# Start-up work rescheduled: the spread mask is built after the first normalisation on GpSimd, pool_set counts are renumbered, and ScalarE runs an early Exp

A Trainium2 kernel in raw Bass, reviewed for correctness before it was run.

## The reference

~~~python
import numpy as np
import jax
import jax.numpy as jnp
def _softmax(x, axis=-1):
    return jax.nn.softmax(x, axis=axis)
def _gelu(x):
    return jax.nn.gelu(x, approximate=True)
def _silu(x):
    return jax.nn.silu(x)
def _sigmoid(x):
    return jax.nn.sigmoid(x)
def _layernorm(x, axis=-1, eps=1e-05):
    m = jnp.mean(x, axis=axis, keepdims=True)
    v = jnp.var(x, axis=axis, keepdims=True)
    return (x - m) / jnp.sqrt(v + eps)
def _scatter_add(tgt, idx, src, axis=0):
    return tgt.at[idx].add(src)
def _segment_sum(src, seg, n):
    return jax.ops.segment_sum(src, seg, n)
kernel_name = 'mk_sandwich_d1_jaxref_r8_bac0d4'
def setup_inputs(seed: int=0):
    np.random.seed(seed)
    _w = jnp.asarray
    def _L0_attn_setup():
        import jax, jax.numpy as jnp
        import numpy as np
        import math
        B, L, D, H = (2, 256, 128, 16)
        def _log_sparse_mask(L):
            m = np.zeros((L, L), dtype=bool)
            for i in range(L):
                for k in range(int(math.log2(i + 1)) + 1):
                    j = i - 2 ** k
                    if j >= 0:
                        m[i, j] = True
                m[i, i] = True
            return m
        key = jax.random.key(seed)
        ks = jax.random.split(key, 9)
        s = 0.02
        return {'x': jax.random.normal(ks[0], (B, L, D), dtype=jnp.float32), 'Wq': jax.random.normal(ks[1], (D, D), dtype=jnp.float32) * s, 'bq': jnp.zeros((D,), dtype=jnp.float32), 'Wk': jax.random.normal(ks[2], (D, D), dtype=jnp.float32) * s, 'bk': jnp.zeros((D,), dtype=jnp.float32), 'Wv': jax.random.normal(ks[3], (D, D), dtype=jnp.float32) * s, 'bv': jnp.zeros((D,), dtype=jnp.float32), 'Wo': jax.random.normal(ks[4], (D, D), dtype=jnp.float32) * s, 'bo': jnp.zeros((D,), dtype=jnp.float32)}
    _L0_attn_in = _L0_attn_setup()
    def _L0_ffn_setup():
        import jax, jax.numpy as jnp
        import numpy as np
        import math
        BETA = 0.9
        THRESHOLD = 1.0
        NUM_STEPS = 5
        ALPHA = 2.0
        @jax.custom_vjp
        def spike_fn(u):
            return (u > 0).astype(u.dtype)
        def _spike_fwd(u):
            return (spike_fn(u), u)
        def _spike_bwd(u, g):
            s = jnp.pi / 2.0 * ALPHA * u
            return (g * (ALPHA / 2.0) / (1.0 + s * s),)
        spike_fn.defvjp(_spike_fwd, _spike_bwd)
        key = jax.random.key(seed)
        k1, k2, k3 = jax.random.split(key, 3)
        n_embd = 128
        x = jax.random.normal(k1, (4, 256, n_embd), dtype=jnp.float32)
        W_fc = jax.random.normal(k2, (4 * n_embd, n_embd), dtype=jnp.float32) / math.sqrt(n_embd)
        W_proj = jax.random.normal(k3, (n_embd, 4 * n_embd), dtype=jnp.float32) / math.sqrt(4 * n_embd)
        return {'x': x, 'W_fc': W_fc, 'W_proj': W_proj}
    _L0_ffn_in = _L0_ffn_setup()
    _d = {'L0_attn_x': _L0_attn_in['x'], 'L0_attn_Wq': _L0_attn_in['Wq'], 'L0_attn_bq': _L0_attn_in['bq'], 'L0_attn_Wk': _L0_attn_in['Wk'], 'L0_attn_bk': _L0_attn_in['bk'], 'L0_attn_Wv': _L0_attn_in['Wv'], 'L0_attn_bv': _L0_attn_in['bv'], 'L0_attn_Wo': _L0_attn_in['Wo'], 'L0_attn_bo': _L0_attn_in['bo'], 'L0_ffn_W_fc': _L0_ffn_in['W_fc'], 'L0_ffn_W_proj': _L0_ffn_in['W_proj']}
    _x0 = _d['L0_attn_x']
    _d['L0_attn_x'] = jax.random.normal(jax.random.fold_in(jax.random.key(seed), 1), (4, 1024, 128), dtype=_x0.dtype)
    del _x0
    return _d
def reference(L0_attn_x, L0_attn_Wq, L0_attn_bq, L0_attn_Wk, L0_attn_bk, L0_attn_Wv, L0_attn_bv, L0_attn_Wo, L0_attn_bo, L0_ffn_W_fc, L0_ffn_W_proj):
    def _L0_attn_ref(x, Wq, bq, Wk, bk, Wv, bv, Wo, bo):
        import jax, jax.numpy as jnp
        import numpy as np
        import math
        B, L, D, H = (2, 256, 128, 16)
        def _log_sparse_mask(L):
            m = np.zeros((L, L), dtype=bool)
            for i in range(L):
                for k in range(int(math.log2(i + 1)) + 1):
                    j = i - 2 ** k
                    if j >= 0:
                        m[i, j] = True
                m[i, i] = True
            return m
        Bx, Lx, Dx = x.shape
        dh = Dx // H
        scale = math.sqrt(dh)
        mask = jnp.asarray(_log_sparse_mask(Lx))
        q = (x @ Wq.T + bq).reshape(Bx, Lx, H, dh)
        k = (x @ Wk.T + bk).reshape(Bx, Lx, H, dh)
        v = (x @ Wv.T + bv).reshape(Bx, Lx, H, dh)
        raw = jnp.einsum('blhd,bmhd->bhlm', q, k)
        scores = jnp.where(mask, raw, 0.0) / scale
        attn = jax.nn.softmax(scores, axis=-1)
        out = jnp.einsum('bhlm,bmhd->blhd', attn, v).reshape(Bx, Lx, Dx)
        return out @ Wo.T + bo
    def _L0_ffn_ref(x, W_fc, W_proj):
        import jax, jax.numpy as jnp
        import numpy as np
        import math
        BETA = 0.9
        THRESHOLD = 1.0
        NUM_STEPS = 5
        ALPHA = 2.0
        @jax.custom_vjp
        def spike_fn(u):
            return (u > 0).astype(u.dtype)
        def _spike_fwd(u):
            return (spike_fn(u), u)
        def _spike_bwd(u, g):
            s = jnp.pi / 2.0 * ALPHA * u
            return (g * (ALPHA / 2.0) / (1.0 + s * s),)
        spike_fn.defvjp(_spike_fwd, _spike_bwd)
        h = jnp.square(jax.nn.relu(jnp.einsum('bsd,fd->bsf', x, W_fc)))
        y = jnp.einsum('bsf,df->bsd', h, W_proj)
        def step(mem, _):
            reset = jax.lax.stop_gradient(spike_fn(mem - THRESHOLD))
            mem_new = BETA * mem + y - reset * THRESHOLD
            spk = spike_fn(mem_new - THRESHOLD)
            return (mem_new, spk)
        mem0 = jnp.zeros_like(y)
        _, spks = jax.lax.scan(step, mem0, None, length=NUM_STEPS)
        return jnp.sum(spks, axis=0) / NUM_STEPS
    x = L0_attn_x
    x = x + _layernorm(_L0_attn_ref(_layernorm(x, axis=-1), L0_attn_Wq, L0_attn_bq, L0_attn_Wk, L0_attn_bk, L0_attn_Wv, L0_attn_bv, L0_attn_Wo, L0_attn_bo), axis=-1)
    x = x + _layernorm(_L0_ffn_ref(_layernorm(x, axis=-1), L0_ffn_W_fc, L0_ffn_W_proj), axis=-1)
    return x
_drawn_inputs = setup_inputs
def setup_inputs(seed=0):
    import zlib
    import numpy as np
    out = dict(_drawn_inputs(seed))
    spreads = {'L0_attn_bq': (0.0, 0.8),
     'L0_attn_bk': (0.0, 0.8),
     'L0_attn_bv': (0.0, 0.1),
     'L0_attn_bo': (0.0, 0.1)}
    factors = {'L0_attn_Wq': 8.0, 'L0_attn_Wk': 8.0}
    for name, (base, spread) in spreads.items():
        noise = np.random.default_rng([zlib.crc32(name.encode()), seed]).standard_normal(out[name].shape)
        drawn = base * np.exp(spread * noise) if base else spread * noise
        out[name] = jnp.asarray(drawn.astype(out[name].dtype))
    for name, factor in factors.items():
        out[name] = (out[name] * factor).astype(out[name].dtype)
    return out
~~~

## The kernel before

This version passed the check below.

~~~python
from contextlib import ExitStack
import numpy as np
import concourse.bass as bass
from concourse import mybir
F32 = mybir.dt.float32
F32R = mybir.dt.float32r
ALU = mybir.AluOpType
ACT = mybir.ActivationFunctionType
AX = mybir.AxisListType
BETA, THRESHOLD, STEPS = 0.9, 1.0, 5
EPS = 1e-5
P = 128
PE_ORDER = [
    ("values", 0, 0), ("attention", -1, 1), ("scores", 0, 0), ("scores", 0, 1), ("scores", 0, 2),
    ("turn ff", -1, 0), ("up", -1, 0), ("down", -1, 0), ("turn in", 1, 0), ("turn in", 1, 1),
    ("queries", 1, 0), ("keys", 1, 0), ("turn ff", -1, 1), ("up", -1, 1), ("down", -1, 1),
    ("spread", 0, 0), ("spread", 0, 1), ("attention", 0, 0)]
ACT_ORDER = [
    ("values", 0, 0), ("attention", -1, 1), ("norm mid", -1, 0), ("norm ff", -1, 0),
    ("norm mid", -1, 1), ("turned ff", -1, 0), ("hidden", -1, 0), ("exp", 0, 0),
    ("outputs", -1, 0), ("norm in", 1, 0), ("norm in", 1, 1), ("turned in", 1, 0),
    ("turned in", 1, 1), ("norm ff", -1, 1), ("queries, keys", 1, 0), ("turned ff", -1, 1),
    ("rounded", 0, 0), ("rounded", 0, 1), ("hidden", -1, 1), ("outputs", -1, 1), ("norm out", -1, 0),
    ("norm out", -1, 1), ("attention", 0, 0)]
DVE_ORDER = [
    ("products", 0, 0), ("moments mid", -1, 0), ("products", 0, 1), ("moments ff", -1, 0),
    ("products", 0, 2), ("moments mid", -1, 1), ("moments in", 1, 0), ("moments in", 1, 1),
    ("max and shift", 0, 0), ("moments ff", -1, 1), ("sum of v", 0, 0), ("inverse", 0, 0),
    ("spikes", -1, 0), ("moments out", -1, 0), ("rests", 0, 0), ("weights * v", 0, 0), ("spikes", -1, 1),
    ("moments out", -1, 1), ("weights * v", 0, 1)]
POOL_ORDER = [
    ("rsqrt mid", -1, 0), ("residual", -1, 0), ("rsqrt ff", -1, 0), ("rsqrt mid", -1, 1),
    ("residual", -1, 1), ("rsqrt in", 1, 0), ("rsqrt in", 1, 1), ("differences", 0, 0),
    ("rsqrt ff", -1, 1), ("normalise", 0, 0), ("rests", 0, 1), ("rsqrt out", -1, 0),
    ("final", -1, 0), ("merge", 0, 0), ("rsqrt out", -1, 1), ("final", -1, 1), ("merge", 0, 1)]
BANKS = {"values": 2, "queries": 2, "keys": 2, "turn in": 1, "turn ff": 1, "attention": 1,
         "up": 4, "down": 1}
X_ORDER = [(stage, lag, part, BANKS[stage]) for stage, lag, part in PE_ORDER if stage in BANKS]
def spikes_of(y):
    y = np.float32(y)
    mem, spikes = np.float32(0), 0
    for _ in range(STEPS):
        reset = np.float32(mem - np.float32(THRESHOLD) > 0)
        mem = np.float32(np.float32(np.float32(BETA) * mem) + y) - reset * np.float32(THRESHOLD)
        spikes += int(mem - np.float32(THRESHOLD) > 0)
    return spikes
def spike_thresholds():
    found = []
    for n in range(STEPS):
        low, high = np.float32(0), np.float32(2 * THRESHOLD)
        while np.nextafter(low, high) < high:
            middle = np.float32((low + high) / 2)
            if middle in (low, high):
                middle = np.nextafter(low, high)
            low, high = (middle, high) if spikes_of(middle) <= n else (low, middle)
        found.append(float(low))
    return found
def log_sparse_block(nc, x, wq_t, bq, wk_t, bk, wv_t, bv, wo_t, bo, wfc_t, wproj_t, out):
    B, L, D = x.shape
    H = 16
    HD = D // H
    FF = wfc_t.shape[1]
    FB = FF // P
    TB = L // P
    HALF = L // 2
    OFFSETS = [0] + [1 << k for k in range(L.bit_length() - 1)]
    NK = len(OFFSETS)
    SLOTS = NK + 1
    BASE = NK
    PAD = OFFSETS[-1]
    SCALE = 1.0 / float(np.sqrt(HD))
    GROUPS = [range(g, min(g + 4, NK)) for g in range(0, NK, 4)]
    PAIRS = [(k, k + 1) for k in range(0, NK - 1, 2)]
    THRESHOLDS = spike_thresholds()
    SPREADS = []
    for h in range(2):
        t0, t1 = h * TB // 2, (h + 1) * TB // 2
        SPREADS.append([(pair, t, 2) for pair in PAIRS for t in range(t0, t1, 2)]
                       + [((NK - 1,), t, 2) for t in range(t0, t1, 2) if t * P >= PAD]
                       + [((BASE,), t0, TB // 2)])
    NW = 3
    NX = 2
    S0, NS = len(SPREADS[0]), len(SPREADS[0]) + len(SPREADS[1])
    assert D == P and L == 1024 and NS % NW == 0 and SLOTS * P == 3 * 512
    x_rows = x.rearrange("b (i p) d -> b p i d", p=P)
    out_rows = out.rearrange("b (i p) d -> b p i d", p=P)
    ctx = ExitStack()
    with ctx:
        def sb(name, shape, dt=F32):
            return ctx.enter_context(nc.sbuf_tensor(name, shape, dt))
        def pb(name, shape, dt=F32):
            return ctx.enter_context(nc.psum_tensor(name, shape, dt))
        def sem(name):
            return ctx.enter_context(nc.semaphore(name))
        wq_sb, wk_sb, wv_sb, wo_sb = (sb(n, [P, D]) for n in ("wq_sb", "wk_sb", "wv_sb", "wo_sb"))
        wfc_sb = sb("wfc_sb", [P, FF])
        wproj_sb = sb("wproj_sb", [P, FB, D])
        bias_cols = sb("bias_cols", [P, 3])
        bo_row = sb("bo_row", [P, D])
        bo_hi, bo_lo = sb("bo_hi", [P, D], F32R), sb("bo_lo", [P, D], F32R)
        first_row = sb("first_row", [P, P])
        first_row_r = sb("first_row_r", [P, P], F32R)
        ident = sb("ident", [P, P])
        head_sum = sb("head_sum", [P, 2, 32])
        spread = sb("spread", [P, TB // 2, P])
        spread_r = sb("spread_r", [P, TB // 2, P], F32R)
        neg_half = sb("neg_half", [P, TB])
        x_all = sb("x_all", [P, B, TB, D])
        xn_in, xn_ff = sb("xn_in", [P, TB, D]), sb("xn_ff", [P, TB, D])
        xnT_in, xnT_ff = sb("xnT_in", [P, L]), sb("xnT_ff", [P, L])
        qT, kT = sb("qT", [P, L]), sb("kT", [P, L])
        vT = sb("vT", [P, PAD + L])
        v_parts = sb("v_parts", [P, 2])
        v_total = sb("v_total", [P, 1])
        qk = sb("qk", [P, NK, L])
        wv = sb("wv", [P, NK, L])
        s_max, s_sum, z_inv = sb("s_max", [P, P]), sb("s_sum", [P, P]), sb("z_inv", [P, P])
        es = sb("es", [P, SLOTS, P])
        wt = sb("wt", [P, SLOTS, P])
        wt_parts = sb("wt_parts", [P, 2, SLOTS, P], F32R)
        attn = sb("attn", [P, TB, D])
        hid = sb("hid", [P, FB, L])
        y_sb = sb("y_sb", [P, TB, D])
        spikes = sb("spikes", [P, TB, D])
        LN = ("in", "mid", "ff", "out")
        sums = {n: sb(f"sums_{n}", [P, TB, 6]) for n in LN}
        mom = {n: sb(f"mom_{n}", [P, TB, 2]) for n in LN}
        neg_mean = {n: sb(f"neg_mean_{n}", [P, TB]) for n in LN}
        var_eps = {n: sb(f"var_eps_{n}", [P, TB]) for n in LN}
        rstd = {n: sb(f"rstd_{n}", [P, TB]) for n in LN}
        shift = {n: sb(f"shift_{n}", [P, TB]) for n in LN}
        scores = pb("scores", [P, SLOTS, P])
        wbank = [pb(f"wbank{i}", [P, 512]) for i in range(NW)]
        xbank = [pb(f"xbank{i}", [P, 512]) for i in range(NX)]
        NG = len(GROUPS)
        MERGES = [(0, 2, 2), (4, 6, 4), (0, 4, 4), (0, 8, 5)]
        NM = len(MERGES)
        EARLY = [(wq_sb[:, :], wq_t), (wk_sb[:, :], wk_t), (bias_cols[:, 0:1], bq), (bias_cols[:, 1:2], bk),
                 (bias_cols[:, 2:3], bv), (wv_sb[:, :], wv_t), (wo_sb[:, :], wo_t)]
        def first(b):
            return isinstance(b, int) and b == 0
        def fill(stage, b, h=0):
            at = [(name, half) for name, _, half, _ in X_ORDER].index((stage, h))
            step = b - X_ORDER[at][1]
            def banks(it, upto):
                return sum(n for _, lag, _, n in X_ORDER[:upto] if 0 <= it + lag < B)
            if isinstance(step, int):
                return sum(banks(it, len(X_ORDER)) for it in range(-1, step)) + banks(step, at)
            whole = banks(1, len(X_ORDER))
            return (step - 1) * whole + sum(banks(it, len(X_ORDER)) for it in (-1, 0)) + banks(1, at)
        def fill_bank(stage, b, h=0):
            lag = next(lag for name, lag, half, _ in X_ORDER if (name, half) == (stage, h))
            return fill(stage, b if isinstance(b, int) else 1 + lag, h) % NX
        def run(engine, order, stages, constants=None):
            for it in range(-1, B + 1):
                if it == 0 and constants:
                    constants()
                for stage, lag, part in order:
                    if 0 <= it + lag < B:
                        stages[stage](it + lag, part)
        def per_slot(row):
            return row.unsqueeze(1).to_broadcast([P, NK, P])
        def rows_of(bank):
            return xbank[bank][:, :].rearrange("p (i d) -> p i d", d=D)
        def packed_rows(packed, h):
            return packed[h * P // 2:(h + 1) * P // 2, :, :]
        def rounded_rows(h):
            return wt_parts[h * P // 2:(h + 1) * P // 2, h, :, :]
        def rest_rows(h):
            return wt_parts[(1 - h) * P // 2:(2 - h) * P // 2, h, :, :]
        def half_rows(h):
            return slice(4 * h, 4 * h + 4)
        def two_offsets(tokens, step):
            partitions, run = tokens.ap
            return bass.AP(tensor=tokens.tensor, offset=tokens.offset,
                           ap=[list(partitions), [step, 2], list(run)])
        early_in, late_in, bo_in = sem("early_in"), sem("late_in"), sem("bo_in")
        x_first = [sem("x_first_0"), sem("x_first_1")]
        x_in, stored = sem("x_in"), sem("stored")
        pool_set, dve_set = sem("pool_set"), sem("dve_set")
        ln_sums = {n: sem(f"ln_sums_{n}") for n in LN}
        ln_mom = {n: sem(f"ln_mom_{n}") for n in LN}
        ln_var = {n: sem(f"ln_var_{n}") for n in LN}
        ln_rstd = {n: sem(f"ln_rstd_{n}") for n in LN}
        ln_shift = {n: sem(f"ln_shift_{n}") for n in LN}
        ln_done = {n: sem(f"ln_done_{n}") for n in LN}
        x_filled, x_emptied = sem("x_filled"), sem("x_emptied")
        hid_ready = sem("hid_ready")
        v_summed = sem("v_summed")
        qk_ready = sem("qk_ready")
        scores_ready = sem("scores_ready")
        max_ready, shifted, exp_ready = sem("max_ready"), sem("shifted"), sem("exp_ready")
        sum_ready, z_ready, inv_ready = sem("sum_ready"), sem("z_ready"), sem("inv_ready")
        diff_ready, wt_ready = sem("diff_ready"), sem("wt_ready")
        hi_ready = sem("hi_ready")
        lo_ready = [sem("lo_ready_0"), sem("lo_ready_1")]
        spread_ready = sem("spread_ready")
        wv_ready = sem("wv_ready")
        merged = sem("merged")
        x1_ready, out_ready = sem("x1_ready"), sem("out_ready")
        spike_step = sem("spike_step")
        block = ctx.enter_context(nc.Block())
        @block.sync
        def _(sp):
            for h in range(2):
                sp.dma_start(x_all[:, 0, half_rows(h), :], x_rows[0, :, half_rows(h), :])\
                    .then_inc(x_first[h], 16)
            sp.dma_start(wfc_sb[:, :], wfc_t).then_inc(late_in, 16)
            sp.dma_start(wproj_sb[:, :, :], wproj_t.rearrange("(f p) d -> p f d", p=P))\
                .then_inc(late_in, 16)
            sp.wait_ge(pool_set, 1)
            sp.dma_start(bo_row[0:1, :], bo).then_inc(bo_in, 16)
            for b in range(1, B):
                if b >= 2:
                    sp.wait_ge(x_in, 16 * (b - 1))
                sp.dma_start(x_all[:, b, :, :], x_rows[b, :, :, :]).then_inc(x_in, 16)
            for b in range(B):
                for h in range(2):
                    sp.wait_ge(out_ready, 2 * b + h + 1)
                    sp.dma_start(out_rows[b, :, half_rows(h), :], x_all[:, b, half_rows(h), :])\
                        .then_inc(stored, 16)
            sp.wait_ge(stored, 16 * 2 * B)
        @block.gpsimd
        def _(pool):
            g = nc.gpsimd
            g.memset(bo_row[:, :], 0.0).then_inc(pool_set, 1)
            g.memset(ident[:, :], 0.0)
            g.memset(first_row[:, :], 0.0)
            g.memset(head_sum[:, :, :], 1.0)
            g.memset(spread[:, :, :], 0.0)
            g.memset(neg_half[:, :], -0.5).then_inc(pool_set, 1)
            pool.wait_ge(pool_set, 2)
            g.affine_select(out=ident[:, :], in_=ident[:, :], compare_op=ALU.not_equal, fill=1.0,
                            base=0, pattern=[[-1, P]], channel_multiplier=1)
            g.affine_select(out=first_row[:, :], in_=first_row[:, :], compare_op=ALU.not_equal,
                            fill=1.0, base=0, pattern=[[0, P]], channel_multiplier=1)
            g.affine_select(out=head_sum[:, :, :], in_=head_sum[:, :, :], compare_op=ALU.is_ge,
                            fill=0.0, base=0, pattern=[[HD * H, 2], [-HD, 2 * H]],
                            channel_multiplier=1).then_inc(pool_set, 1)
            pool.wait_ge(pool_set, 3)
            g.affine_select(out=head_sum[:, :, :], in_=head_sum[:, :, :], compare_op=ALU.is_ge,
                            fill=0.0, base=HD - 1, pattern=[[-HD * H, 2], [HD, 2 * H]],
                            channel_multiplier=-1)
            for half in range(2):
                for t in range(TB // 2):
                    part = spread[:, t, :].rearrange("p (h d) -> p h d", d=HD)
                    last = g.affine_select(out=part, in_=part, compare_op=ALU.not_equal, fill=1.0,
                                           base=-H * t - half * P // 2, pattern=[[-1, H], [0, HD]],
                                           channel_multiplier=1)
                last.then_inc(pool_set, 1)
                pool.wait_ge(pool_set, 4 + half)
            def rsqrt(n, b, h):
                pool.wait_ge(ln_var[n], 2 * b + h + 1)
                if not first(b):
                    pool.wait_ge(ln_done[n], 2 * b + h - 1)
                r = half_rows(h)
                g.tensor_tensor(out=rstd[n][:, r], in0=var_eps[n][:, r], in1=neg_half[:, r],
                                op=ALU.pow).then_inc(ln_rstd[n], 1)
                pool.wait_ge(ln_rstd[n], 2 * b + h + 1)
                g.tensor_tensor(out=shift[n][:, r], in0=neg_mean[n][:, r], in1=rstd[n][:, r],
                                op=ALU.mult).then_inc(ln_shift[n], 1)
            def differences(b, h):
                pool.wait_ge(exp_ready, b + 1)
                if not first(b):
                    pool.wait_ge(lo_ready[0], b)
                    pool.wait_ge(lo_ready[1], b)
                g.tensor_tensor(out=wt[:, 0:NK, :], in0=es[:, 0:NK, :], in1=per_slot(es[:, BASE, :]),
                                op=ALU.subtract).then_inc(diff_ready, 1)
            def normalise(b, h):
                pool.wait_ge(inv_ready, b + 1)
                pool.wait_ge(diff_ready, b + 1)
                g.tensor_tensor(out=wt[:, BASE, :], in0=es[:, BASE, :], in1=z_inv[:, :], op=ALU.mult)
                g.tensor_tensor(out=wt[:, 0:NK, :], in0=wt[:, 0:NK, :], in1=per_slot(z_inv[:, :]),
                                op=ALU.mult).then_inc(wt_ready, 1)
            def low_parts(b, h):
                pool.wait_ge(hi_ready, 2 * b + h + 1)
                if not first(b):
                    pool.wait_ge(spread_ready, NS * (b - 1) + (NS if h else S0))
                g.tensor_tensor(out=rest_rows(h), in0=packed_rows(wt, h),
                                in1=rounded_rows(h).bitcast(F32),
                                op=ALU.subtract).then_inc(lo_ready[h], 1)
                pool.wait_ge(lo_ready[h], b + 1)
            def merge(b, h):
                tok = slice(h * HALF, (h + 1) * HALF)
                for n, (into, other, pairs) in enumerate(MERGES):
                    pool.wait_ge(wv_ready, NS * b + S0 * h + 2 * pairs)
                    if n >= 2:
                        pool.wait_ge(merged, NM * (2 * b + h) + n)
                    g.tensor_tensor(out=wv[:, into:into + 2, tok], in0=wv[:, into:into + 2, tok],
                                    in1=wv[:, other:other + 2, tok], op=ALU.add).then_inc(merged, 1)
            def residual(b, h):
                pool.wait_ge(ln_done["mid"], 2 * b + h + 1)
                r = half_rows(h)
                g.tensor_tensor(out=x_all[:, b, r, :], in0=x_all[:, b, r, :], in1=attn[:, r, :],
                                op=ALU.add).then_inc(x1_ready, 1)
            def final(b, h):
                pool.wait_ge(ln_done["out"], 2 * b + h + 1)
                r = half_rows(h)
                g.tensor_tensor(out=x_all[:, b, r, :], in0=x_all[:, b, r, :], in1=spikes[:, r, :],
                                op=ALU.add).then_inc(out_ready, 1)
            run(pool, POOL_ORDER, {
                "differences": differences, "normalise": normalise, "rests": low_parts,
                "merge": merge, "residual": residual, "final": final,
                "rsqrt in": lambda b, h: rsqrt("in", b, h), "rsqrt mid": lambda b, h: rsqrt("mid", b, h),
                "rsqrt ff": lambda b, h: rsqrt("ff", b, h), "rsqrt out": lambda b, h: rsqrt("out", b, h)})
        @block.scalar
        def _(act):
            s = nc.scalar
            def empty(stage, b, h, n, dst, func=ACT.Identity, **more):
                act.wait_ge(x_filled, fill(stage, b, h) + n + 1)
                bank = (fill_bank(stage, b, h) + n) % NX
                src = rows_of(bank) if len(dst.shape) == 3 else xbank[bank][:, :]
                s.activation(dst, src, func, **more).then_inc(x_emptied, 1)
            def norm(n, b, h, src, dst):
                act.wait_ge(ln_shift[n], 2 * b + h + 1)
                for i in range(4 * h, 4 * h + 4):
                    row = s.activation(dst[:, i, :], src[:, i, :], ACT.Identity,
                                       bias=shift[n][:, i:i + 1], scale=rstd[n][:, i:i + 1])
                row.then_inc(ln_done[n], 1)
            def norm_in(b, h):
                if not first(b):
                    act.wait_ge(x_filled, fill("turn in", b - 1, h) + 1)
                norm("in", b, h, x_all[:, b, :, :], xn_in)
            def norm_ff(b, h):
                if not first(b):
                    act.wait_ge(x_filled, fill("turn ff", b - 1, h) + 1)
                norm("ff", b, h, x_all[:, b, :, :], xn_ff)
            def turned_in(b, h):
                if not first(b):
                    act.wait_ge(x_filled, fill("values", b - 1) + 2)
                empty("turn in", b, h, 0, xnT_in[:, h * HALF:(h + 1) * HALF])
            def turned_ff(b, h):
                if not first(b):
                    act.wait_ge(x_filled, fill("up", b - 1, h) + FB)
                empty("turn ff", b, h, 0, xnT_ff[:, h * HALF:(h + 1) * HALF])
            def queries_keys(b, h):
                if first(b):
                    act.wait_ge(early_in, 16 * len(EARLY))
                if not first(b):
                    act.wait_ge(qk_ready, NG * b)
                for c, (stage, dst) in enumerate((("queries", qT), ("keys", kT))):
                    for n in range(2):
                        empty(stage, b, 0, n, dst[:, n * HALF:(n + 1) * HALF],
                              bias=bias_cols[:, c:c + 1])
            def values(b, h):
                if not first(b):
                    act.wait_ge(wv_ready, NS * b)
                for n in range(2):
                    empty("values", b, 0, n, vT[:, PAD + n * HALF:PAD + (n + 1) * HALF],
                          bias=bias_cols[:, 2:3], accum_out=v_parts[:, n:n + 1])
            def exponent(b, h):
                act.wait_ge(shifted, b + 1)
                s.activation(es[:, :, :], es[:, :, :], ACT.Exp, scale=SCALE).then_inc(exp_ready, 1)
            def high_parts(b, h):
                act.wait_ge(wt_ready, b + 1)
                if not first(b):
                    act.wait_ge(spread_ready, NS * (b - 1) + (NS if h else S0))
                s.activation(rounded_rows(h), packed_rows(wt, h), ACT.Identity).then_inc(hi_ready, 1)
            def attention_rows(b, h):
                if not first(b):
                    act.wait_ge(x1_ready, 2 * b + h - 1)
                empty("attention", b, h, 0, attn[:, half_rows(h), :])
            def hidden(b, h):
                if not first(b):
                    act.wait_ge(x_filled, fill("down", b - 1, h) + 1)
                part = [hid[:, f, h * HALF:(h + 1) * HALF] for f in range(FB)]
                for f in range(FB + 1):
                    if f < FB:
                        empty("up", b, h, f, part[f], ACT.Relu)
                    if f >= 1:
                        act.wait_ge(x_emptied, fill("up", b, h) + f)
                        s.activation(part[f - 1], part[f - 1], ACT.Square).then_inc(hid_ready, 1)
            def outputs(b, h):
                if not first(b):
                    act.wait_ge(spike_step, STEPS * (2 * b + h - 1))
                empty("down", b, h, 0, y_sb[:, half_rows(h), :])
            for dst, src in EARLY:
                act.dma_start(dst, src).then_inc(early_in, 16)
            run(act, ACT_ORDER, {
                "values": values, "queries, keys": queries_keys, "turned in": turned_in,
                "turned ff": turned_ff, "norm in": norm_in, "norm ff": norm_ff,
                "norm mid": lambda b, h: norm("mid", b, h, attn, attn),
                "norm out": lambda b, h: norm("out", b, h, spikes, spikes),
                "exp": exponent, "rounded": high_parts, "attention": attention_rows,
                "hidden": hidden, "outputs": outputs})
        @block.vector
        def _(dve):
            v = nc.vector
            def moments(n, b, h, src, eps):
                at, r = 2 * b + h + 1, half_rows(h)
                if not first(b):
                    dve.wait_ge(ln_mom[n], at - 2)
                for i in range(4 * h, 4 * h + 4):
                    last = v.bn_stats(sums[n][:, i, :], src[:, i, :])
                last.then_inc(ln_sums[n], 1)
                dve.wait_ge(ln_sums[n], at)
                if not first(b):
                    dve.wait_ge(ln_var[n], at - 2)
                for i in range(4 * h, 4 * h + 4):
                    last = v.bn_aggr(mom[n][:, i, :], sums[n][:, i, :])
                last.then_inc(ln_mom[n], 1)
                dve.wait_ge(ln_mom[n], at)
                if not first(b):
                    dve.wait_ge(ln_shift[n], at - 2)
                v.tensor_scalar(neg_mean[n][:, r], mom[n][:, r, 0], -1.0, None, ALU.mult)
                v.tensor_scalar(var_eps[n][:, r], mom[n][:, r, 1], eps, None, ALU.add)\
                    .then_inc(ln_var[n], 1)
            def products(b, g):
                if g == 0:
                    dve.wait_ge(x_emptied, fill("keys", b) + 2)
                if not first(b):
                    dve.wait_ge(scores_ready, NG * (b - 1) + g + 1)
                for k in GROUPS[g]:
                    o = OFFSETS[k]
                    last = v.tensor_tensor(out=qk[:, k, o:L], in0=qT[:, o:L], in1=kT[:, 0:L - o],
                                           op=ALU.mult)
                last.then_inc(qk_ready, 1)
            def shift_scores(b, h):
                dve.wait_ge(scores_ready, NG * b + NG)
                v.tensor_reduce(s_max[:, :], scores[:, :, :].rearrange("p k t -> p t k"), AX.X,
                                ALU.max).then_inc(max_ready, 1)
                dve.wait_ge(max_ready, b + 1)
                if not first(b):
                    dve.wait_ge(wt_ready, b)
                v.tensor_tensor(out=es[:, :, :], in0=scores[:, :, :],
                                in1=s_max[:, :].unsqueeze(1).to_broadcast([P, SLOTS, P]),
                                op=ALU.subtract).then_inc(shifted, 1)
            def inverse(b, h):
                dve.wait_ge(exp_ready, b + 1)
                v.tensor_reduce(s_sum[:, :], es[:, 0:NK, :].rearrange("p k t -> p t k"), AX.X,
                                ALU.add).then_inc(sum_ready, 1)
                dve.wait_ge(sum_ready, b + 1)
                v.scalar_tensor_tensor(out=s_sum[:, :], in0=es[:, BASE, :], scalar=float(L - NK),
                                       in1=s_sum[:, :], op0=ALU.mult, op1=ALU.add).then_inc(z_ready, 1)
                dve.wait_ge(z_ready, b + 1)
                if not first(b):
                    dve.wait_ge(wt_ready, b)
                v.reciprocal(z_inv[:, :], s_sum[:, :]).then_inc(inv_ready, 1)
            def low_parts(b, h):
                dve.wait_ge(hi_ready, 2 * b + h + 1)
                if not first(b):
                    dve.wait_ge(spread_ready, NS * (b - 1) + (NS if h else S0))
                v.tensor_tensor(out=rest_rows(h), in0=packed_rows(wt, h),
                                in1=rounded_rows(h).bitcast(F32),
                                op=ALU.subtract).then_inc(lo_ready[h], 1)
            def value_total(b, h):
                dve.wait_ge(x_emptied, fill("values", b) + 2)
                v.tensor_tensor(out=v_total[:, :], in0=v_parts[:, 0:1], in1=v_parts[:, 1:2],
                                op=ALU.add).then_inc(v_summed, 1)
            def weighted_values(b, h):
                dve.wait_ge(x_emptied, fill("values", b) + 2)
                if not first(b):
                    dve.wait_ge(x_filled, fill("attention", b - 1, h) + 1)
                done = NS * b + S0 * h
                for n, (slots, t0, blocks) in enumerate(SPREADS[h]):
                    dve.wait_ge(spread_ready, done + n + 1)
                    lo, hi = t0 * P, (t0 + blocks) * P
                    k, bank = slots[0], wbank[(S0 * h + n) % NW]
                    if len(slots) == 2:
                        back = vT[:, PAD + lo - OFFSETS[k]:PAD + hi - OFFSETS[k]]
                        both = two_offsets(back, OFFSETS[k] - OFFSETS[k + 1])
                        last = v.tensor_tensor(out=wv[:, k:k + 2, lo:hi],
                                               in0=bank[:, :].rearrange("p (k t) -> p k t", k=2),
                                               in1=both, op=ALU.mult)
                    elif k != BASE:
                        last = v.tensor_tensor(out=wv[:, k, lo:hi], in0=bank[:, 0:hi - lo],
                                               in1=vT[:, PAD + lo - OFFSETS[k]:PAD + hi - OFFSETS[k]],
                                               op=ALU.mult)
                    elif lo < PAD:
                        dve.wait_ge(v_summed, b + 1)
                        last = v.tensor_scalar(wv[:, NK - 1, lo:hi], bank[:, :], v_total[:, 0:1], None,
                                               ALU.mult)
                    else:
                        dve.wait_ge(wv_ready, done + n)
                        last = v.scalar_tensor_tensor(out=wv[:, NK - 1, lo:hi], in0=bank[:, :],
                                                      scalar=v_total[:, 0:1], in1=wv[:, NK - 1, lo:hi],
                                                      op0=ALU.mult, op1=ALU.add)
                    last.then_inc(wv_ready, 1)
            def count_spikes(b, h):
                if not first(b):
                    dve.wait_ge(out_ready, 2 * b + h - 1)
                dve.wait_ge(x_emptied, fill("down", b, h) + 1)
                y, c = y_sb[:, half_rows(h), :], spikes[:, half_rows(h), :]
                for n, threshold in enumerate(THRESHOLDS):
                    if n == 0:
                        last = v.tensor_scalar(c, y, threshold, None, ALU.is_gt)
                    else:
                        dve.wait_ge(spike_step, STEPS * (2 * b + h) + n)
                        last = v.scalar_tensor_tensor(out=c, in0=y, scalar=threshold, in1=c,
                                                      op0=ALU.is_gt, op1=ALU.add)
                    last.then_inc(spike_step, 1)
            def mid_moments(b, h):
                dve.wait_ge(x_emptied, fill("attention", b, h) + 1)
                moments("mid", b, h, attn, EPS)
            def ff_moments(b, h):
                dve.wait_ge(x1_ready, 2 * b + h + 1)
                moments("ff", b, h, x_all[:, b, :, :], EPS)
            def in_moments(b, h):
                if first(b):
                    dve.wait_ge(x_first[h], 16)
                else:
                    dve.wait_ge(x_in, 16 * b)
                moments("in", b, h, x_all[:, b, :, :], EPS)
            def out_moments(b, h):
                dve.wait_ge(spike_step, STEPS * (2 * b + h + 1))
                moments("out", b, h, spikes, EPS * STEPS ** 2)
            def constants():
                v.memset(vT[:, 0:PAD], 0.0)
                for k in range(1, NK):
                    v.memset(qk[:, k, 0:OFFSETS[k]], 0.0)
                v.memset(scores[:, BASE, :], 0.0).then_inc(dve_set, 1)
                dve.wait_ge(pool_set, 5)
                dve.wait_ge(bo_in, 16)
                v.tensor_copy(spread_r[:, :, :], spread[:, :, :])
                v.tensor_copy(first_row_r[:, :], first_row[:, :])
                v.tensor_copy(bo_hi[:, :], bo_row[:, :]).then_inc(dve_set, 1)
                dve.wait_ge(dve_set, 2)
                v.tensor_tensor(out=bo_lo[:, :], in0=bo_row[:, :], in1=bo_hi[:, :].bitcast(F32),
                                op=ALU.subtract).then_inc(dve_set, 1)
            run(dve, DVE_ORDER, {
                "products": products, "max and shift": shift_scores, "sum of v": value_total,
                "inverse": inverse, "rests": low_parts, "weights * v": weighted_values, "spikes": count_spikes,
                "moments in": in_moments, "moments mid": mid_moments, "moments ff": ff_moments,
                "moments out": out_moments}, constants)
        @block.tensor
        def _(pe):
            t = nc.tensor
            def bank_for(stage, b, h, n):
                at = fill(stage, b, h) + n - NX + 1
                if not isinstance(at, int) or at >= 1:
                    pe.wait_ge(x_emptied, at)
                return (fill_bank(stage, b, h) + n) % NX
            def turn(stage, norm, b, h, src):
                pe.wait_ge(ln_done[norm], 2 * b + h + 1)
                bank = xbank[bank_for(stage, b, h, 0)]
                for i in range(4):
                    last = t.transpose(bank[:, i * P:(i + 1) * P], src[:, 4 * h + i, :], ident[:, :])
                last.then_inc(x_filled, 1)
            def project(stage, w, b):
                if first(b):
                    pe.wait_ge(early_in, 16 * len(EARLY))
                pe.wait_ge(x_emptied, fill("turn in", b, 1) + 1)
                for n in range(2):
                    bank = xbank[bank_for(stage, b, 0, n)]
                    t.matmul(bank[:, :], w[:, :], xnT_in[:, n * HALF:(n + 1) * HALF], start=True,
                             stop=True).then_inc(x_filled, 1)
            def score(b, g):
                pe.wait_ge(qk_ready, NG * b + g + 1)
                if first(b):
                    pe.wait_ge(pool_set, 5)
                    pe.wait_ge(dve_set, 1)
                if not first(b) and g == 0:
                    pe.wait_ge(shifted, b)
                k0, k1 = GROUPS[g][0], GROUPS[g][-1] + 1
                for half in range(2):
                    for j in range(4):
                        tok = (2 * j + half) * P
                        last = t.matmul(scores[32 * j:32 * j + 32, k0:k1, :], head_sum[:, half, :],
                                        qk[:, k0:k1, tok:tok + P], start=half == 0, stop=half == 1)
                last.then_inc(scores_ready, 1)
            def spread_weights(b, h):
                pe.wait_ge(hi_ready, 2 * b + h + 1)
                pe.wait_ge(lo_ready[h], b + 1)
                if first(b):
                    pe.wait_ge(dve_set, 2)
                for i, (slots, t0, blocks) in enumerate(SPREADS[h]):
                    n = S0 * h + i
                    if not first(b) or n >= NW:
                        pe.wait_ge(wv_ready, NS * b + n - NW + 1)
                    ks = slice(slots[0], slots[-1] + 1)
                    bank = wbank[n % NW][:, 0:len(slots) * blocks * P]\
                        .rearrange("p (k t) -> p k t", k=len(slots))
                    for i in range(blocks):
                        last = t.matmul(bank[:, :, i * P:(i + 1) * P],
                                        spread_r[:, (t0 + i) % (TB // 2), :],
                                        wt_parts[:, h, ks, :], start=True, stop=True)
                    last.then_inc(spread_ready, 1)
            def attention_out(b, h):
                bank = bank_for("attention", b, h, 0)
                if first(b):
                    pe.wait_ge(dve_set, 3)
                for part, start in ((bo_hi, True), (bo_lo, False)):
                    t.matmul(rows_of(bank), first_row_r[:, :],
                             part[:, :].unsqueeze(1).to_broadcast([P, 4, D]), start=start, stop=False)
                pe.wait_ge(merged, NM * (2 * b + h + 1))
                pe.wait_ge(wv_ready, NS * b + (NS if h else S0))
                for i in range(4):
                    tok = (4 * h + i) * P
                    for k in (0, 1, NK - 1):
                        last = t.matmul(xbank[bank][:, i * P:(i + 1) * P], wv[:, k, tok:tok + P],
                                        wo_sb[:, :], start=False, stop=i == 3 and k == NK - 1)
                last.then_inc(x_filled, 1)
            def feed_forward_up(b, h):
                if first(b):
                    pe.wait_ge(late_in, 32)
                pe.wait_ge(x_emptied, fill("turn ff", b, h) + 1)
                for f in range(FB):
                    bank = xbank[bank_for("up", b, h, f)]
                    t.matmul(bank[:, :], wfc_sb[:, f * P:(f + 1) * P],
                             xnT_ff[:, h * HALF:(h + 1) * HALF], start=True, stop=True)\
                        .then_inc(x_filled, 1)
            def feed_forward_down(b, h):
                bank = xbank[bank_for("down", b, h, 0)]
                pe.wait_ge(hid_ready, FB * (2 * b + h + 1))
                for i in range(4):
                    tok = (4 * h + i) * P
                    for f in range(FB):
                        last = t.matmul(bank[:, i * P:(i + 1) * P], hid[:, f, tok:tok + P],
                                        wproj_sb[:, f, :], start=f == 0, stop=f == FB - 1)
                last.then_inc(x_filled, 1)
            pe.wait_ge(pool_set, 3)
            run(pe, PE_ORDER, {
                "values": lambda b, h: project("values", wv_sb, b),
                "queries": lambda b, h: project("queries", wq_sb, b),
                "keys": lambda b, h: project("keys", wk_sb, b),
                "turn in": lambda b, h: turn("turn in", "in", b, h, xn_in),
                "turn ff": lambda b, h: turn("turn ff", "ff", b, h, xn_ff),
                "scores": score, "spread": spread_weights, "attention": attention_out,
                "up": feed_forward_up, "down": feed_forward_down})
def kernel(L0_attn_x, L0_attn_Wq, L0_attn_bq, L0_attn_Wk, L0_attn_bk, L0_attn_Wv, L0_attn_bv,
           L0_attn_Wo, L0_attn_bo, L0_ffn_W_fc, L0_ffn_W_proj):
    import concourse.bacc as bacc
    from concourse.bass_utils import run_bass_kernel_spmd
    col = lambda a: np.asarray(a).reshape(-1, 1)
    laid = {
        "x": np.asarray(L0_attn_x),
        "wq_t": np.asarray(L0_attn_Wq).T, "bq": col(L0_attn_bq),
        "wk_t": np.asarray(L0_attn_Wk).T, "bk": col(L0_attn_bk),
        "wv_t": np.asarray(L0_attn_Wv).T, "bv": col(L0_attn_bv),
        "wo_t": np.asarray(L0_attn_Wo).T, "bo": np.asarray(L0_attn_bo).reshape(1, -1),
        "wfc_t": np.asarray(L0_ffn_W_fc).T, "wproj_t": np.asarray(L0_ffn_W_proj).T,
    }
    laid = {n: np.ascontiguousarray(a) for n, a in laid.items()}
    nc = bacc.Bacc("TRN2", target_bir_lowering=False, num_devices=1)
    args = [nc.dram_tensor(n, a.shape, F32, kind="ExternalInput").ap() for n, a in laid.items()]
    out = nc.dram_tensor("out", laid["x"].shape, F32, kind="ExternalOutput").ap()
    log_sparse_block(nc, *args, out)
    result = run_bass_kernel_spmd(nc, [laid], core_ids=[0])
    return result.results[0]["out"]
~~~

## The change

The change shortens the start of the kernel. The sixteen-head `spread` mask, not needed until the first weights are spread, moves out of GpSimd's preamble into a `constants()` step that runs at trip 0, so the first `rsqrt in` stages no longer queue behind eight `affine_select` instructions. The `pool_set` counts are renumbered so that TensorE's scores wait only for `head_sum` while VectorE waits for the finished mask. ScalarE also runs one small `Exp` into a new `warm` column, taking the activation-table load while the inputs are still arriving.

~~~diff
--- before.py
+++ after.py
@@ -104,8 +104,9 @@
         head_sum = sb("head_sum", [P, 2, 32])
         spread = sb("spread", [P, TB // 2, P])
         spread_r = sb("spread_r", [P, TB // 2, P], F32R)
         neg_half = sb("neg_half", [P, TB])
+        warm = sb("warm", [P, 1])
         x_all = sb("x_all", [P, B, TB, D])
         xn_in, xn_ff = sb("xn_in", [P, TB, D]), sb("xn_ff", [P, TB, D])
         xnT_in, xnT_ff = sb("xnT_in", [P, L]), sb("xnT_ff", [P, L])
         qT, kT = sb("qT", [P, L]), sb("kT", [P, L])
@@ -239,17 +240,9 @@
                             channel_multiplier=1).then_inc(pool_set, 1)
             pool.wait_ge(pool_set, 3)
             g.affine_select(out=head_sum[:, :, :], in_=head_sum[:, :, :], compare_op=ALU.is_ge,
                             fill=0.0, base=HD - 1, pattern=[[-HD * H, 2], [HD, 2 * H]],
-                            channel_multiplier=-1)
-            for half in range(2):
-                for t in range(TB // 2):
-                    part = spread[:, t, :].rearrange("p (h d) -> p h d", d=HD)
-                    last = g.affine_select(out=part, in_=part, compare_op=ALU.not_equal, fill=1.0,
-                                           base=-H * t - half * P // 2, pattern=[[-1, H], [0, HD]],
-                                           channel_multiplier=1)
-                last.then_inc(pool_set, 1)
-                pool.wait_ge(pool_set, 4 + half)
+                            channel_multiplier=-1).then_inc(pool_set, 1)
             def rsqrt(n, b, h):
                 pool.wait_ge(ln_var[n], 2 * b + h + 1)
                 if not first(b):
                     pool.wait_ge(ln_done[n], 2 * b + h - 1)
@@ -297,13 +290,22 @@
                 pool.wait_ge(ln_done["out"], 2 * b + h + 1)
                 r = half_rows(h)
                 g.tensor_tensor(out=x_all[:, b, r, :], in0=x_all[:, b, r, :], in1=spikes[:, r, :],
                                 op=ALU.add).then_inc(out_ready, 1)
+            def constants():
+                for half in range(2):
+                    for t in range(TB // 2):
+                        part = spread[:, t, :].rearrange("p (h d) -> p h d", d=HD)
+                        last = g.affine_select(out=part, in_=part, compare_op=ALU.not_equal, fill=1.0,
+                                               base=-H * t - half * P // 2, pattern=[[-1, H], [0, HD]],
+                                               channel_multiplier=1)
+                    last.then_inc(pool_set, 1)
+                    pool.wait_ge(pool_set, 5 + half)
             run(pool, POOL_ORDER, {
                 "differences": differences, "normalise": normalise, "rests": low_parts,
                 "merge": merge, "residual": residual, "final": final,
                 "rsqrt in": lambda b, h: rsqrt("in", b, h), "rsqrt mid": lambda b, h: rsqrt("mid", b, h),
-                "rsqrt ff": lambda b, h: rsqrt("ff", b, h), "rsqrt out": lambda b, h: rsqrt("out", b, h)})
+                "rsqrt ff": lambda b, h: rsqrt("ff", b, h), "rsqrt out": lambda b, h: rsqrt("out", b, h)}, constants)
         @block.scalar
         def _(act):
             s = nc.scalar
             def empty(stage, b, h, n, dst, func=ACT.Identity, **more):
@@ -373,8 +375,10 @@
             def outputs(b, h):
                 if not first(b):
                     act.wait_ge(spike_step, STEPS * (2 * b + h - 1))
                 empty("down", b, h, 0, y_sb[:, half_rows(h), :])
+            act.wait_ge(pool_set, 1)
+            s.activation(warm[:, :], bo_row[:, D - 1:D], ACT.Exp)
             for dst, src in EARLY:
                 act.dma_start(dst, src).then_inc(early_in, 16)
             run(act, ACT_ORDER, {
                 "values": values, "queries, keys": queries_keys, "turned in": turned_in,
@@ -508,9 +512,9 @@
                 v.memset(vT[:, 0:PAD], 0.0)
                 for k in range(1, NK):
                     v.memset(qk[:, k, 0:OFFSETS[k]], 0.0)
                 v.memset(scores[:, BASE, :], 0.0).then_inc(dve_set, 1)
-                dve.wait_ge(pool_set, 5)
+                dve.wait_ge(pool_set, 6)
                 dve.wait_ge(bo_in, 16)
                 v.tensor_copy(spread_r[:, :, :], spread[:, :, :])
                 v.tensor_copy(first_row_r[:, :], first_row[:, :])
                 v.tensor_copy(bo_hi[:, :], bo_row[:, :]).then_inc(dve_set, 1)
@@ -546,9 +550,9 @@
                              stop=True).then_inc(x_filled, 1)
             def score(b, g):
                 pe.wait_ge(qk_ready, NG * b + g + 1)
                 if first(b):
-                    pe.wait_ge(pool_set, 5)
+                    pe.wait_ge(pool_set, 4)
                     pe.wait_ge(dve_set, 1)
                 if not first(b) and g == 0:
                     pe.wait_ge(shifted, b)
                 k0, k1 = GROUPS[g][0], GROUPS[g][-1] + 1
~~~

## The check

The check is the build for the chip, then a run in the instruction-level simulator with its race detector on. The run must end, and the outputs must be finite and agree with the reference within bounds. The ways it can end:

A. it passes
B. a data race: two accesses to the same memory (SBUF, PSUM or DRAM) that nothing orders, a PSUM bank conflict among them
C. a semaphore race: a wait that different increments can meet, or an increment or clear that is not ordered with a wait and can change what the wait sees
D. deadlock or hang: instructions wait on each other for ever, whether the build finds the cycle, the simulator stops, or the run times out
E. NaN or inf turns up in an output or on the way
F. wrong values: finite, but they differ from the reference by more than the check allows
G. a read of memory that was never written or still holds another tile's data, or an access out of bounds
H. the build refuses the kernel: no space, an operand or instruction that the hardware rules do not allow, or a check of the builder such as low-precision accumulation
I. the chip stops the program with an error

## The review, before the run

**pool_set counts.** The increments are now:
- 1: memset of `bo_row`.
- 2: memset of `neg_half`.
- 3: first `head_sum` select.
- 4: second `head_sum` select.
- 5 and 6: the two halves of `spread`.

GpSimd waits for 2 and 3 as before, then `pool.wait_ge(pool_set, 5 + half)` gives 5 and 6. Nothing waits for 4 on GpSimd itself, but no later GpSimd instruction reads `head_sum`. The increments come from one engine in program order, as 1 and 2 already did.

**Readers of the constants.**
- `ident`: TensorE's opening `pe.wait_ge(pool_set, 3)` covers it, since its select precedes increment 3.
- `head_sum`: `pe.wait_ge(pool_set, 4)` covers the second select. Safe.
- `spread` and `first_row`: VectorE's `dve.wait_ge(pool_set, 6)` covers both. TensorE reads only the rounded copies, behind `dve_set` 2 or 3. Safe.
- `neg_half`: read by `rsqrt` after `pool.wait_ge(pool_set, 2)`. Safe.
- `spread` in place: its memset lies before increment 2. The second half's selects reread the first half's output only after the wait for 5. Safe.

**Deadlock.** `run` calls `constants()` at `it == 0`. At `it == -1` GpSimd does only `rsqrt in` for batch 0, which needs VectorE's `moments in` and, through it, `x_first`. VectorE issues those moments at its own `it == -1`, before its constants wait for 6. ScalarE's `norm in` needs only `ln_shift`. ScalarE's new wait for 1 is met by GpSimd's first instruction, so the `EARLY` loads are only slightly delayed. No cycle.

**The warm activation.** This place deserves the least trust:

`act.wait_ge(pool_set, 1)`
`s.activation(warm[:, :], bo_row[:, D - 1:D], ACT.Exp)`

The wait orders the read after `g.memset(bo_row[:, :], 0.0)`, so nothing uninitialised is read. But `bo_row` has a second writer on the sync queue:

`sp.wait_ge(pool_set, 1)`
`sp.dma_start(bo_row[0:1, :], bo).then_inc(bo_in, 16)`

The DMA writes partition 0, columns 0 to 127. With `D == P == 128` the activation reads column 127 on all 128 partitions. The two share partition 0, column 127, which is bytes 508 to 511 of that row.

Both sides wait for the same `pool_set` value 1 and for nothing of each other. ScalarE does not wait for `bo_in`. The sync engine does not wait for any ScalarE semaphore, and the activation increments none. The four DMAs that sync issues earlier create no edge to ScalarE. `pool_set` 1 therefore releases the read and the write together.

Taking the last column does not avoid the DMA, because the DMA covers the whole row. A source that the DMA never touches, such as `neg_half` after `pool_set` 2, would have been disjoint.

The value is harmless: `warm` is never read, and Exp of 0 or of a small bias is finite. The output would be right, but a race detector judges ordering, not use, and this is an unordered read and DMA write of the same SBUF bytes.

**Other points.** `warm` is a separate `[P, 1]` allocation, written once. The Exp function and SBUF operand forms already occur in `exponent`. Space grows by one column. Numerics and PSUM bank order (`X_ORDER`, `fill`) are unchanged.

Chances: A 7%, B 87%, C 2%, D 1%, E 0.5%, F 0.5%, G 1%, H 1%, I 0%.
Forecast: B

## The result

The version failed with a data race.

~~~text
RaceCondition: Single-core race (core 0)
WRITE(bo_row) without proper synchronization with prior op READ(bo_row) which is Activation instruction #1, but this WRITE is only synchronized with Activation instructions through #0. The current op is SDMA packets on HWDGE queue of SP (qSPDynamicHW) engines 0 (#4 on engine 0).
Prior Instruction I-436 : ACT Activation wait:S[pool_set]>=1 out=[dt.float32@warm_set:[[1, 128], [1, 1]]] in=[dt.float32@bo_row_set+127:[[128, 128], [1, 1]], 0, 1, 0] func=ActivationFunctionType.Exp 
Current Instruction I-57 :  SP DMACopy wait:S[pool_set]>=1 out=[dt.float32@bo_row_set:[[128, 1], [1, 128]]] in=[dt.float32@bo_set:[[128, 1], [1, 128]]] queue=qSPDynamicHW mode=Copy oob_is_err=True cce_op=AluOpType.bypass single_packet=False ant_dge_precooked=True  update:S[bo_in]+=16
~~~

## The repair

A later version passed the same check. Against the failing version:

~~~diff
--- before.py
+++ after.py
@@ -224,6 +224,7 @@
         @block.gpsimd
         def _(pool):
             g = nc.gpsimd
+            g.memset(warm[:, :], 0.0)
             g.memset(bo_row[:, :], 0.0).then_inc(pool_set, 1)
             g.memset(ident[:, :], 0.0)
             g.memset(first_row[:, :], 0.0)
@@ -377,7 +378,7 @@
                     act.wait_ge(spike_step, STEPS * (2 * b + h - 1))
                 empty("down", b, h, 0, y_sb[:, half_rows(h), :])
             act.wait_ge(pool_set, 1)
-            s.activation(warm[:, :], bo_row[:, D - 1:D], ACT.Exp)
+            s.activation(warm[:, :], warm[:, :], ACT.Exp)
             for dst, src in EARLY:
                 act.dma_start(dst, src).then_inc(early_in, 16)
             run(act, ACT_ORDER, {
~~~

## Which parts matter

Each of these was run through the same check:

- only the part of the repair at lines 227 to 227 (from `g.memset(bo_row[:, :], 0.0).then_inc(pool_set, 1)`) of the failing version: failed with a data race, as before
- only the part of the repair at lines 380 to 380 (from `s.activation(warm[:, :], bo_row[:, D - 1:D], ACT.Exp)`) of the failing version: read memory that it had not written, or went out of bounds ("RuntimeError: Attempt to read data for sbuf tensor warm (id: 23) accessed memory that's uninitialized")

## Why

The fault is the added line `s.activation(warm[:, :], bo_row[:, D - 1:D], ACT.Exp)`, set against an existing line on the sync engine, `sp.dma_start(bo_row[0:1, :], bo).then_inc(bo_in, 16)`.

The tool's message gives both footprints. The read is `bo_row_set+127:[[128, 128], [1, 1]]`: column 127 on all 128 partitions. The write is `bo_row_set:[[128, 1], [1, 128]]`: partition 0, columns 0 to 127. They share one element, partition 0, column 127, which is bytes 508 to 511 of that row.

The message also shows that both instructions carry the same wait, `S[pool_set]>=1`. That wait orders each of them after `g.memset(bo_row[:, :], 0.0).then_inc(pool_set, 1)`, but it does not order them against each other.

No other edge exists. Before its DMA the sync engine waits on nothing that follows the activation, and the activation increments no semaphore. ScalarE does not wait for `bo_in`. In the simulator the read was the prior op, and the write was "only synchronized with Activation instructions through #0", which falls short of that read, #1.

The repair has two lines, and the runs of parts show that both are needed.

- Changing only the activation, so that it reads `warm`, took away the read of `bo_row` but failed on "accessed memory that's uninitialized", because nothing had written `warm`.
- Adding only `g.memset(warm[:, :], 0.0)` failed with the same race, because the activation still read `bo_row`.

Together they cure the fault and do not merely hide it. The Exp now reads and writes `warm`, which no DMA touches. The memset of `warm` stands before the memset of `bo_row` on GpSimd, so the existing wait for `pool_set` 1 covers it, and the check accepted that order. No new semaphore was needed.

The rest of the change has nothing to do with the failure. The move of the `spread` mask into `constants()`, the new increment after the second `head_sum` select, and the waits for 4, 6 and `5 + half` are all unchanged in the version that passed.

The runs do not settle whether other repairs would pass. Making the sync engine wait on a semaphore raised by the activation, or taking the input from `neg_half` after `pool_set` 2, are both not run. They also do not show whether the early Exp saves time.

## On a chip

By the code, the race itself could not change the output: the activation only reads `bo_row`, and nothing uses `warm` afterwards, so a zero, a bias value or a half-landed word would all be thrown away. The objection is therefore the checker's alone in this case; it rests on the code, and no run on a chip is shown.

## The review in hindsight

The review named the right pair of instructions and the right letter. The deciding step was to ask who else writes the operand of the new instruction after the wait that guards it: "`bo_row` has a second writer on the sync queue". It then intersected the two footprints at partition 0, column 127, and saw that "`pool_set` 1 therefore releases the read and the write together". The tool's message shows the same two access patterns and the same wait on both.

It also separated harmless data from missing order: "a race detector judges ordering, not use". That kept it from passing the kernel because `warm` is unused. Its clearance of the renumbered counts held, since they stayed as they were in the version that passed.

The alternative source it offered, `neg_half`, was not run. No real flaw is visible in the argument.

## What to carry to other kernels

When a new instruction borrows an existing buffer as a dummy input, list every writer of that buffer, DMAs included, and intersect the footprints element by element. Two engines that wait for the same semaphore value are, by that wait, ordered after its producer and not against each other. An unused result does not excuse an unordered read, and a private scratch buffer that an activation such as this Exp reads must itself be written before it is read, as the run with only the activation changed shows.
